# Transformer layer: layer norm, causal attention and top-two mixture of experts

A Trainium2 kernel in raw Bass, and a series of changes to it. Each change is traced through the code, then its result is given.

The kernel runs five hand-written instruction streams, one per engine, ordered only by semaphores. `vec` and `pool` normalise the batches into `xn`, `act` and `pe` transpose them, and `pe` computes gate logits and V into `bank[0]` to `bank[3]`, with `act` or `vec` copying each result out. `k_and_q` then produces k in `bank[0]` and q in `bank[1]` per batch, `act` copies them into `qkf`, and they are split into bf16 parts while `vec` runs the routing as a `chain` counted on `route`. Attention walks quads of heads in half-steps through the rings `U` and `W`: `vec` forms the products, diagonal blocks are masked and counted on `w_mask`, the squares are counted on `r_ready`, and `pe` accumulates in `bank[3]`. The expert network follows on rows that `pool` scatters by indirect DMA.

## The inputs

The reference program's inputs, by name, type and shape:

~~~text
L0_attn_x: float32 [4, 1024, 128]
L0_attn_W_attn: float32 [128, 384]
L0_attn_b_attn: float32 [384]
L0_attn_W_proj: float32 [128, 128]
L0_attn_b_proj: float32 [128]
L0_attn_score_gain: float32 []
L0_ffn_gate_w: float32 [128, 8]
L0_ffn_gate_b: float32 [8]
L0_ffn_w1: float32 [8, 128, 256]
L0_ffn_b1: float32 [8, 256]
L0_ffn_w2: float32 [8, 128, 256]
L0_ffn_b2: float32 [8, 256]
L0_ffn_wg: float32 [8, 256, 256]
L0_ffn_bg: float32 [8, 256]
L0_ffn_w3: float32 [8, 256, 128]
L0_ffn_b3: float32 [8, 128]
~~~

## The kernel

This version passes the check below. Parts that the changes do not touch are left out, as marked.

~~~python
from contextlib import ExitStack
import concourse.bass as bass
from concourse import mybir
F32 = mybir.dt.float32
BF16 = mybir.dt.bfloat16
I32 = mybir.dt.int32
ALU = mybir.AluOpType
ACT = mybir.ActivationFunctionType
AX = mybir.AxisListType.X
P = 128
LN_EPS = 1e-5
SMALL = 1e-6
HUGE = 1e30
TINY = 1e-37
HALF = 512
TERMS = ((0, 3, 0), (3, 5, 1), (5, 6, 2))
NK = 6
VW = 10
SUM_R, SUM_U = 8, 9
def wait(engine, semaphore, value):
    if isinstance(value, int) and value <= 0:
        return
    engine.wait_ge(semaphore, value)
def layer_kernel(nc, x, w_attn, b_attn, w_proj, b_proj, score_gain, gate_w, gate_b,
                 w1, b1, w2, b2, wg, bg, w3, b3, out):
    B, T, C = x.shape
    E, _, F = w1.shape
    H = 16
    D = C // H
    N = B * T
    NT = N // P
    TB = T // P
    assert C == P and D == 8 and F == 2 * P
    TOPK = 2
    NX = -(-(N * TOPK + E * (P - 1)) // P)
    NX += -NX % 4
    XW = C + 2
    NQ = B * H // 4
    CH = T // HALF
    STEPS = [(c, j) for c in range(CH) for j in range(TB) if P * j < HALF * (c + 1)]
    NS = len(STEPS)
    NH = 2 * NS
    LOW = [max(0, P * j - HALF * c) for c, j in STEPS]
    DIAG = [P * j >= HALF * c for c, j in STEPS]
    ND = 2 * sum(DIAG)
    masks_to = lambda y: y // NH * ND + sum(DIAG[z // 2] for z in range(y % NH + 1))
    PIECES, MCOLS = [], TB - 1
# ... lines 48 to 63 left out
    NP = len(PIECES)
    ENDS = [max(k for k in range(NS) if STEPS[k][0] == c) for c in range(CH)]
    LAST = [2 * max(k for k in range(NS) if STEPS[k][0] == c) + 1 for c in range(CH)]
    PLAN = ["V", "VA", "V", "VA", "V", "VA", "VA", "VA", "", "V", "", "", "V", "", "", "",
            "V", "VA", "V", "VA", "V", "VA", "VA", "VA"]
    PIECE_OF = [(h, e) for h in range(NH) for e in PLAN[h]]
    assert len(PIECE_OF) == NP
    R_POOL = {1, 3, 5, 7, 8, 10, 12, 14, 17, 19, 21, 23}
    RLAG, AVLAG = 2, 5
    NU, NW = 8, 8
    NSLOT, NPB = 5, 2
    QUAD_SLOTS = -(-4 * NS // NSLOT) * NSLOT
    slot_of = lambda n: n % (4 * NS) % NSLOT
    def slot_free(n):
        q, k = divmod(n, 4 * NS)
        v = q * QUAD_SLOTS + k - NSLOT
        return v // QUAD_SLOTS * 4 * NS + min(v % QUAD_SLOTS + 1, 4 * NS)
    def pieces_done(m, engine):
        q, k = divmod(m, NP)
        return q * sum(e == engine for _, e in PIECE_OF) + sum(e == engine for _, e in PIECE_OF[:k + 1])
    NE = B - 1
    MID = NQ // 2 - 1
    def by_pool(i, y):
        if isinstance(i, int) and (i == 0 and y < POOL_FROM or i > 0 and y < 0):
            return False
        return y % NH in R_POOL
    POOL_FROM = 2 * NH - 16
    DRAIN = ((0, 1), (2, 3), (4, 5))
    ROUTE_M, ROUTE_PLACES, ROUTE_STEPS = 13, 30, 33
    ctx = ExitStack()
    with ctx:
        def sb(name, shape, dt=F32):
            return ctx.enter_context(nc.sbuf_tensor(name, shape, dt))
        def sem(name):
            return ctx.enter_context(nc.semaphore(name))
        def dram(name, shape, dt=F32):
            return nc.dram_tensor(name, shape, dt, kind="Internal").ap()
# ... lines 101 to 109 left out
        ones = sb("ones", [P, P])
        causal = sb("causal", [P, P])
        usel = sb("usel", [P, VW])
        iota8 = sb("iota8", [P, E])
        iota_t = sb("iota_t", [P, NT])
        iota_x = sb("iota_x", [P, NX + 4])
        wa = sb("wa", [P, 3 * C])
        wgate = sb("wgate", [P, E])
        wp = sb("wp", [P, C])
        bq = sb("bq", [P, 1])
        bq_s = sb("bq_s", [P, 1])
        bv = sb("bv", [P, C])
        sel = sb("sel", [P, TB, C])
        bgate = sb("bgate", [P, E])
# ... lines 124 to 138 left out
        w12, wgs, w3s, b12, bgs, b3s = [weights.enter_context(nc.sbuf_tensor(name, shape, F32)) for name, shape in (
# ... lines 140 to 143 left out
        x_t = weights.enter_context(nc.sbuf_tensor("x_t", [P, NT, C], F32))
        qkf = x_t[:, :, :].rearrange("p n c -> p (n c)").rearrange("p (a s t) -> p a s t", a=2, s=2)
        early = weights.enter_context(ExitStack())
        xnb = [early.enter_context(nc.sbuf_tensor(f"xnb{i}", [P, TB, C], F32)) for i in range(2)]
        xnT = [early.enter_context(nc.sbuf_tensor(f"xnT{i}", [P, T], F32)) for i in range(2)]
        vb = [early.enter_context(nc.sbuf_tensor(f"vb{i}", [P, 4, TB, 4, VW], F32)) for i in range(2)]
        xnT_all = early.enter_context(nc.sbuf_tensor("xnT_all", [P, B, T], F32))
        early.close()
        parts = [weights.enter_context(nc.sbuf_tensor(f"parts{b}", [P, 2, 3, T], BF16)) for b in (0, 2)]
        weights.enter_context(nc.sbuf_tensor("rest_of_vb", [P, 2 * (TB * C + T + 4 * TB * 4 * VW) - 6 * T], F32))
        parts.append(weights.enter_context(nc.sbuf_tensor("parts3", [P, 2, 3, T], BF16)))
# ... lines 155 to 160 left out
        bank = [ctx.enter_context(nc.psum_tensor(f"bank{i}", [P, 2, HALF], F32)) for i in range(4)]
        c_pool, c_vec = sem("constants_pool"), sem("constants_vec")
        w_in, w_ffn = sem("small_weights_in"), sem("ffn_weights_in")
        x_in, w_late = [sem("x_in0"), sem("x_in1")], sem("late_weights_in")
        xn_ready = [sem("xn_ready_vec"), sem("xn_ready_pool")]
        s_gain = sem("gain_sign")
        ln_v, ln_s = sem("ln_vector"), sem("ln_sqrt")
        xnb_ready, tr_done, xnT_ready = sem("xnb_ready"), sem("xn_transposed"), sem("xnT_ready")
        xnT_kept = sem("xnT_kept")
        q_mm, k_mm, v_mm, g_mm = sem("q_mm"), sem("k_mm"), sem("v_mm"), sem("gate_mm")
        qk_f = sem("qk_float_ready")
        v_ev, lg_ev, k_mean, m_mm = sem("v_evacuated"), sem("logits_evacuated"), sem("k_mean"), sem("k_mean_mm")
        part_a, part_b = sem("part_rounded"), sem("second_part_rounded_vec")
        part_v, part_p = [[sem(f"{n}_{e}") for e in ("pool", "vec")] for n in ("part_rest", "last_part_rounded")]
        part_out = [sem(f"parts_stored{b}") for b in range(B)]
        v_out = [sem("v_stored0"), sem("v_stored1")]
# ... lines 177 to 195 left out
        B_POOL = 2
# ... lines 197 to 200 left out
        def tmp(name, shape, dt=F32):
            return phase.enter_context(nc.sbuf_tensor(name, shape, dt))
# ... lines 203 to 215 left out
        phase.enter_context(nc.sbuf_tensor("before_rest", [P, NU * 2 * HALF], F32))
# ... lines 217 to 220 left out
        U = [tmp(f"U{i}", [P, 2, HALF]) for i in range(NU)]
        W = [tmp(f"W{i}", [P, 2, HALF]) for i in range(NW)]
# ... lines 223 to 226 left out
        QS = [tmp(f"QS{i}", [P, 2, T], BF16) for i in range(2)]
        KS = [tmp(f"KS{i}", [P, 4, T], BF16) for i in range(2)]
        VS = [tmp(f"VS{i}", [P, TB, 4, VW]) for i in range(2)]
# ... lines 230 to 242 left out
        phase.close()
        x_v = x.rearrange("b (t p) c -> p (b t) c", p=P)
        out_v = out.rearrange("b (t p) c -> p (b t) c", p=P)
        flat = [bk[:, :, :].rearrange("p a n -> p (a n)") for bk in bank]
        row = lambda v: v.rearrange("(a n) -> a n", a=1)
        s_q = s_d.rearrange("k (q g) t -> q k g t", g=4)
        v_bias = bv[:, :].unsqueeze(1).to_broadcast([P, TB, C])
        qk_q = qk_d.rearrange("s (q hh r d) k t -> s q r (d k) hh t", hh=2, r=2, d=D)
        def rows_of(ap, n):
            return ap.to_broadcast([P, n])
        score = lambda n: bank[slot_of(n) // 2][:, slot_of(n) % 2, :]
        piece = lambda m: bank[2 + m % NPB][:, 1, :]
        def piece_sums(engine, bs, to, quads):
            for e in "VA":
                engine.wait_ge(p_used[e], pieces_done(NP * quads - 1, e))
            by_n = msum[:, :, :, :].rearrange("p (b q) g n -> p n b (q g)", b=B)
            for n in range(TB):
                if n == TB - 1:
                    engine.memset(to[:, :, :, n], 0.0).then_inc(m_row, 1)
                elif TB - 1 + n < MCOLS:
                    engine.tensor_tensor(to[:, :, :, n], by_n[:, n, bs, :], by_n[:, TB - 1 + n, bs, :], ALU.add).then_inc(m_row, 1)
                else:
                    engine.tensor_copy(to[:, :, :, n], by_n[:, n, bs, :]).then_inc(m_row, 1)
        rounds = [x for b in range(B + 1) for x in ((b, 0), (b - 1, 1)) if 0 <= x[0] < B and x[0] < B - 2 * x[1]]
        rounded = lambda b, n, s: 2 * rounds.index((b, n)) + 2 - s
        def take_off(engine, b, s, n):
            e, par = divmod(b, 2)
            if n == 0:
                engine.wait_ge(part_a, rounded(b, 0, s))
                if e:
                    engine.wait_ge(part_p[0], 2 * par + 2 - s)
                engine.tensor_tensor(rest[par][:, s, :], qkf[:, par, s, :], parts[b][:, s, 0, :], ALU.subtract).then_inc(part_v[e], 1)
            else:
                engine.wait_ge(part_b if e else part_a, 2 * par + 2 - s if e else rounded(b, 1, s))
                engine.wait_ge(part_v[e], 2 * par + 2 - s)
                engine.tensor_tensor(parts[b][:, s, 2, :], rest[par][:, s, :], parts[b][:, s, 1, :],
                                     ALU.subtract).then_inc(part_p[e], 1)
        def experts(engine, t):
            at = 4 * (t - 1) if not isinstance(t, int) or t else 0
            return nc.values_load_multi_w_load_instructions(
                te[0:1, at:at + 8] if isinstance(at, int) else te[0:1, bass.ds(at, 8)], engines=[engine],
                min_val=0, max_val=E - 1, skip_runtime_bounds_check_because="te is a minimum with E - 1")[1]
        block = ctx.enter_context(nc.Block())
        @block.sync
        def _(sp):
# ... lines 288 to 292 left out
            for k in range(4):
                sp.dma_start(empty_rows[:, :, k, :], xt4[:, k:k + 1, :].to_broadcast([P, NX // 4, XW])).then_inc(z_out, 16)
            with sp.Fori(0, B // 2) as i:
                for par in range(2):
                    sp.wait_ge(v_ev, i * 2 + par + 3)
                    for hq in range(4):
                        sp.dma_start(v_d[i * 8 + par * 4 + hq].rearrange("p t n -> p (t n)"),
                                     vb[par][:, hq].rearrange("p t g n -> p (t g n)")).then_inc(v_out[par], 16)
            def load_quad(q, par):
                for r in range(2):
                    rows = slice(64 * r, 64 * r + NK * D)
                    sp.dma_start(QS[par][rows, :, :], qk_q[0, q, r]).then_inc(qk_in[par], 16)
                    sp.dma_start(KS[par][rows, r::2, :], qk_q[1, q, r]).then_inc(qk_in[par], 16)
                sp.dma_start(VS[par][:, :, :, :].rearrange("p t g n -> p t (g n)"), v_d[q]).then_inc(qk_in[par], 16)
            def store_quad(q, i, par):
                sp.wait_ge(acc_ev, (q + 1) * CH)
                for k, at in enumerate((SUM_R, SUM_U)):
                    sp.dma_start(s_q[q, k], yq[par][at::32, :, :].rearrange("g c n -> g (c n)")).then_inc(s_out[par], 16)
                for g in range(4):
                    sp.dma_start(y_d[q * 4 + g], yq[par][32 * g:32 * g + D, :, :].rearrange("p c n -> p (c n)"),
                                 ).then_inc(y_out[par], 16)
            for b in range(B):
                of_b = parts[b]
                for n in range(3):
                    for s in (1, 0):
                        if n < 2:
                            wait(sp, *((part_a, rounded(b, n, s)) if n == 0 or b < B // 2 else (part_b, 2 * (b % 2) + 2 - s)))
                        else:
                            sp.wait_ge(part_p[b // 2], 2 * (b % 2) + 2 - s)
# ... lines 322 to 332 left out
            def next_quad(i, par):
                store_quad(i * 2 + par, i, par)
                sp.wait_ge(u_used, i * (2 * NH) + (par + 1) * NH)
                load_quad(i * 2 + (par + 2), par)
# ... lines 337 to 354 left out
            def ffn_sp(i, k):
                wait(sp, f["tx"], i - 3)
                sp.dma_start(xt[k][:, :], xs_t[i]).then_inc(fx[k], 16)
            for i in range(8):
                ffn_sp(i, i % 4)
            def load_y(b):
                sp.dma_start(yT[b][:, :], y_d[b * H:(b + 1) * H].rearrange("h d t -> (h d) t")).then_inc(y_in[b], 16)
            def ffn_tiles_sp(lo, hi):
                with sp.Fori(lo, hi) as t:
                    for k in range(4):
                        ffn_sp(t * 4 + k, k)
# ... lines 366 to 413 left out
            def store(lo, hi):
                sp.dma_start(out_v[:, lo:hi, :], xr[:, lo:hi, :]).then_inc(res_out, 16)
# ... lines 416 to 425 left out
        def _(pool):
# ... lines 427 to 457 left out
            for par in range(2):
                pool.memset(QS[par][:, :, :], 0.0).then_inc(c_pool, 1)
                pool.memset(KS[par][:, :, :], 0.0).then_inc(c_pool, 1)
            for n in range(2):
                for b in range(2):
                    for s in (1, 0):
                        take_off(pool, b, s, n)
            pool.wait_ge(z_out, 16 * 4)
            pool.wait_ge(route, ROUTE_STEPS)
            for k in range(TOPK):
                wait(pool, xs_out, 16 * k * NT)
# ... lines 469 to 472 left out
                for t in range(NT):
                    pool.indirect_dma_start(xs_d, bass.IndirectOffsetOnAxis(pos[:, k, t:t + 1], 0),
                                            xn_row[:, t, :], None).then_inc(xs_out, 16)
            def attention_pool(i, first, drain, start=0):
                for x in range(start, 2 * NH):
                    if not drain and DIAG[x % NH // 2]:
                        pool.wait_ge(w_done, i * (4 * NH) + 2 * (x + 1))
                        pool.tensor_tensor(W[x % NW][:, :, 0:P], W[x % NW][:, :, 0:P],
                                           causal[:, :].unsqueeze(1).to_broadcast([P, 2, P]),
                                           ALU.mult).then_inc(w_mask, 1)
                    y = x - 1
                    if (y < start and first) or (y >= 0 and drain) or not by_pool(i, y):
# ... lines 485 to 490 left out
                    pool.tensor_tensor(W[y % NW][:, :, 0:w], W[y % NW][:, :, 0:w], W[y % NW][:, :, 0:w],
                                       ALU.mult).then_inc(r_ready[y % NW], 1)
            pool.wait_ge(w_mask, masks_to(POOL_FROM - 1))
            attention_pool(0, True, False, POOL_FROM)
            with pool.Fori(1, MID) as i:
# ... lines 496 to 499 left out
            def x_and_bias(b):
                pool.wait_ge(x_again, 16)
                pool.wait_ge(w_late, 48)
                some = xr[:, b * TB:(b + 1) * TB, :]
                pool.tensor_tensor(some, some, bp[:, :].unsqueeze(1).to_broadcast([P, TB, C]), ALU.add).then_inc(res_x, 1)
            def times_scale(b):
                pool.wait_ge(y_in[b], 16)
                pool.wait_ge(sc_in[b], 16)
                pool.tensor_tensor(yT[b][:, :], yT[b][:, :], scale[b][:, :], ALU.mult).then_inc(yn_ready, 1)
            beside = [(4 + 2 * b, x_and_bias, b) for b in range(NE)] + [(10 + 2 * b, times_scale, b) for b in range(NE)]
            beside.append((16, x_and_bias, B - 1))
            done = 0
            for until, work, b in beside + [(NX // 4, None, 0)]:
                with pool.Fori(done, until) as t:
                    for k in range(4):
                        pool.wait_ge(f["wy"], (t * 4 + k + 1) * 2)
                        pool.tensor_tensor(gate_p[:, bass.ds(t * 4 + k, 1)], ones[:, 0:1], ones[:, 0:1], ALU.mult)
                        pool.indirect_dma_start(ys_d, bass.IndirectOffsetOnAxis(row_to[k][:, :], 0),
                                                yb[k][:, :], None).then_inc(fy[k], 16)
                if work:
                    work(b)
# ... lines 521 to 524 left out
            for b in range(B_POOL):
                tiles = slice(b * TB, (b + 1) * TB)
                pool.wait_ge(gathered[b], 16 * TOPK)
                for k in range(TOPK):
                    wait(pool, res_p, b * TOPK + k)
                    pool.tensor_tensor(xr[:, tiles, :], xr[:, tiles, :], gat[:, k, tiles, :], ALU.add).then_inc(res_p, 1)
        @block.scalar
        def _(act):
            act.dma_start(wa[:, :], w_attn).then_inc(w_in, 16)
            act.dma_start(gain[:, :], rows_of(score_gain, 1)).then_inc(w_in, 16)
            act.dma_start(bq[:, :], b_attn[0:C].rearrange("(p a) -> p a", a=1)).then_inc(w_in, 16)
            act.dma_start(bv[:, :], rows_of(row(b_attn[2 * C:3 * C]), C)).then_inc(w_in, 16)
            act.dma_start(wgate[:, :], gate_w).then_inc(w_in, 16)
            act.dma_start(bgate[:, :], rows_of(row(gate_b), E)).then_inc(w_late, 16)
            act.dma_start(wp[:, :], w_proj).then_inc(w_late, 16)
            act.dma_start(bp[:, :], rows_of(row(b_proj), C)).then_inc(w_late, 16)
            act.wait_ge(ln_v, 3 * B + 1)
            act.activation(lnw[:, 1, :], lnw[:, 0, :], ACT.Sqrt).then_inc(ln_s, 1)
            act.wait_ge(w_in, 16 * 5)
            act.activation(gsign[:, 0:1], gain[:, :], ACT.Sign).then_inc(s_gain, 1)
            act.activation(gsign[:, 1:2], gain[:, :], ACT.Abs).then_inc(s_gain, 1)
# ... lines 546 to 548 left out
            with act.Fori(0, B // 2) as i:
                for par in range(2):
                    act.wait_ge(xn_ready[par], i * (1 + par) + (1 + par))
                    act.copy(xnb[par][:, :, :], xn[:, bass.ds(i * 2 * TB + par * TB, TB), :]).then_inc(xnb_ready, 1)
                for par in range(2):
                    act.wait_ge(tr_done, i * 2 + par + 1)
                    act.activation(xnT[par][:, :], flat[par], ACT.Identity,
                                   accum_out=ksum[:, bass.ds(i * 2 + par, 1)]).then_inc(xnT_ready, 1)
                for par in range(2):
                    act.wait_ge(g_mm, i * 2 + par + 1)
                    act.copy(logit[:, bass.ds(i * 2 * TB + par * TB, TB), :].rearrange("p t e -> p (t e)"),
                             bank[par][:, 0, 0:TB * E]).then_inc(lg_ev, 1)
                for par in range(2):
                    act.wait_ge(xnT_ready, i * 2 + par + 1)
                    act.copy(xnT_all[:, bass.ds(i * 2 + par, 1), :].rearrange("p a t -> p (a t)"),
                             xnT[par][:, :]).then_inc(xnT_kept, 1)
            for b, n in rounds:
                par = b % 2
                if (b, n) == (B - 1, 0):
                    act.wait_ge(route, ROUTE_PLACES)
                    act.activation(rs[:, 5, :], rs[:, 4, :], ACT.Exp).then_inc(r_exp, 1)
                if n == 0:
                    act.wait_ge(m_mm, b + 1)
                    act.activation(k_off[:, par:par + 1], bank[2][:, 0, 0:1], ACT.Copy, scale=-1.0 / T).then_inc(k_mean, 1)
                    act.wait_ge(k_mm, b + 1)
                    act.wait_ge(k_mean, b + 1)
                    act.activation(qkf[:, par, 1, :], flat[0], ACT.Identity, bias=k_off[:, par:par + 1]).then_inc(qk_f, 1)
                    act.wait_ge(q_mm, b + 1)
                    act.activation(qkf[:, par, 0, :], flat[1], ACT.Identity,
                                   scale=gsign[:, 0:1], bias=bq_s[:, 0:1]).then_inc(qk_f, 1)
                    for stored in v_out:
                        act.wait_ge(stored, 64 * min(b, B // 2) + 1)
                for s in (1, 0):
                    if n == 0:
                        act.wait_ge(qk_f, 2 * b + 4 - s)
                    else:
                        act.wait_ge(part_v[b // 2], 2 * par + 2 - s)
                    act.copy(parts[b][:, s, n, :], rest[par][:, s, :] if n else qkf[:, par, s, :]).then_inc(part_a, 1)
            act.wait_ge(route, ROUTE_STEPS)
            def attention_act(i, first, drain, xs=range(2 * NH)):
                for x in xs:
# ... lines 590 to 616 left out
                    if z % NH in LAST and not ((z < 0 and first) or (z >= 0 and drain)):
# ... lines 618 to 621 left out
                        if not (isinstance(q, int) and q < 2):
                            act.wait_ge(y_out[z // NH % 2], 64 * (i + z // NH // 2) + z // NH % 2)
                            act.wait_ge(s_out[z // NH % 2], 32 * (i + z // NH // 2) + z // NH % 2)
                        act.copy(yq[z // NH % 2][:, STEPS[z % NH // 2][0], :], bank[3][:, 0, :]).then_inc(acc_ev, 1)
            def msum_at(q, g, col):
                return msum[:, q, g, col:col + 1] if isinstance(q, int) else msum[:, bass.ds(q, 1), g, col]
# ... lines 628 to 630 left out
            def ffn_act(i, par, lo, hi):
                o = 1 - par
                if lo >= 0 and hi > 0:
                    act.wait_ge(f["tx"], i + 1)
                    wait(act, f["mx"], i - 1)
                    act.copy(xT[par][:, :], bank[0][:, 0, 0:P]).then_inc(f["cx"], 1)
                if lo >= 2 and hi > -2:
                    act.wait_ge(f["tz"], i - 1)
                    wait(act, f["mg"], i - 3)
                    act.copy(zT[par][:, :, :].rearrange("p a n -> p (a n)"), bank[1][:, 0, 0:F]).then_inc(f["cz"], 1)
                if lo >= 3 and hi > -3:
                    act.wait_ge(f["bg"], i - 2)
                    wait(act, f["ts"], i - 4)
                    act.activation(sg[o][:, :], gb[o][:, :], ACT.Silu).then_inc(f["sl"], 1)
                if lo >= 4 and hi > -4:
                    act.wait_ge(f["ts"], i - 3)
                    wait(act, f["my"], i - 5)
                    act.copy(sT[par][:, :, :].rearrange("p a n -> p (a n)"), bank[2][:, 0, 0:F]).then_inc(f["cs"], 1)
            for i in range(8):
                if i < len(DRAIN):
# ... lines 651 to 661 left out
        def _(pe):
            pe.wait_ge(c_pool, 13)
            pe.wait_ge(w_in, 16 * 5)
            with pe.Fori(0, B // 2) as i:
                for par in range(2):
                    pe.wait_ge(xnb_ready, i * 2 + par + 1)
                    for t in range(TB):
                        last = pe.transpose(flat[par][:, t * P:(t + 1) * P], xnb[par][:, t, :], ident[:, :])
                    last.then_inc(tr_done, 1)
                for par in range(2):
                    pe.wait_ge(xnT_ready, i * 2 + par + 1)
                    for t in range(TB):
                        last = pe.matmul(bank[par][:, 0, t * E:(t + 1) * E], xnT[par][:, t * P:(t + 1) * P], wgate[:, :],
                                         start=True, stop=True)
                    last.then_inc(g_mm, 1)
                for par in range(2):
                    pe.wait_ge(v_ev, i * 2 + par + 1)
                    for t in range(TB):
                        last = pe.matmul(flat[2 + par][:, t * P:(t + 1) * P], xnT[par][:, t * P:(t + 1) * P],
                                         wa[:, 2 * C:3 * C], start=True, stop=True)
                    last.then_inc(v_mm, 1)
            def k_and_q(b):
                pe.wait_ge(xnT_kept, b + 1)
                for s, done in ((1, k_mm), (0, q_mm)):
                    pe.wait_ge(qk_f, b * 2 + 2 - s)
                    if s == 1:
                        pe.matmul(bank[2][:, 0, 0:1], wa[:, C:2 * C], ksum[:, bass.ds(b, 1)],
                                  start=True, stop=True).then_inc(m_mm, 1)
                    for c in range(CH):
                        last = pe.matmul(bank[1 - s][:, c, :], wa[:, s * C:(s + 1) * C],
                                         xnT_all[:, bass.ds(b, 1), c * HALF:(c + 1) * HALF].rearrange("p a t -> p (a t)"),
                                         start=True, stop=True)
                    last.then_inc(done, 1)
            pe.wait_ge(v_ev, B + 2)
            pe.wait_ge(lg_ev, B)
            k_and_q(0)
            k_and_q(1)
            pe.wait_ge(route, ROUTE_M)
            m_all = rt[4][:, :, :].rearrange("p t e -> p (t e)")
            pe.matmul(bank[3][:, 0, 0:NT * E], tri[:, :], m_all, start=True, stop=True).then_inc(r_mm, 1)
            pe.matmul(bank[3][:, 1, 0:NT * E], ones[:, :], m_all, start=True, stop=True).then_inc(r_mm, 1)
            with pe.Fori(2, B) as b:
                k_and_q(b)
            def attention_pe(i, first, drain, xs=range(2 * NH)):
                for x in xs:
                    par, h = divmod(x, NH)
                    if not drain:
                        c, j = STEPS[h // 2]
                        lo, p = LOW[h // 2], h % 2
                        if h == 0:
                            pe.wait_ge(qk_in[par], (i + 1) * (16 * 5))
                        for r in range(2):
                            wait(pe, w_done, i * (4 * NH) + slot_free(2 * x + r))
                            pe.matmul(score(2 * x + r)[:, 0:HALF - lo], KS[par][:, 2 * p + r, P * j:P * (j + 1)],
                                      QS[par][:, p, HALF * c + lo:HALF * (c + 1)], start=True, stop=True).then_inc(s_ready, 1)
                    for m, (at_h, e) in enumerate(PIECE_OF):
                        if not drain and at_h == h:
                            before = PIECE_OF[m - NPB][1]
                            wait(pe, p_used[before], i * pieces_done(2 * NP - 1, before)
                                 + pieces_done(par * NP + m - NPB, before))
                            at = 0
                            for g, n, k, w, _ in PIECES[m]:
                                last = pe.matmul(piece(m)[:, at:at + w], QS[par][:, g // 2, P * n:P * (n + 1)],
                                                 KS[par][:, g, k:k + w], start=True, stop=True)
                                at += w
                            last.then_inc(p_ready, 1)
                    y, z = x - AVLAG, x - AVLAG - 1
                    has_r = not ((y < 0 and first) or (y >= 0 and drain))
                    has_u = not ((z < 0 and first) or (z >= 0 and drain))
                    if has_r:
                        pe.wait_ge(r_ready[y % NW], i * (2 * NH // NW) + (y // NW + 1))
                    if has_u and z % NH not in LAST:
                        average(z, U[z % NU], True).then_inc(u_used, 1)
                    if has_r:
                        if STEPS[y % NH // 2][1] == 0 and y % 2 == 0:
                            wait(pe, acc_ev, i * (2 * CH) + (y // NH * CH + STEPS[y % NH // 2][0]))
                        average(y, W[y % NW], False).then_inc(r_used, 1)
                        if y % NH in LAST:
                            average(y, U[y % NU], True).then_inc(u_used, 1)
            def average(y, src, of_u):
                c, j = STEPS[y % NH // 2]
                lo = LOW[y % NH // 2]
                for r in range(2):
                    g = y % 2 * 2 + r
                    last = pe.matmul(bank[3][32 * g:32 * g + VW, 0, lo:HALF],
                                     usel[:, :] if of_u else VS[y // NH % 2][:, j, g, :], src[:, r, 0:HALF - lo],
                                     start=(j == 0 and not of_u), stop=(y % NH // 2 in ENDS and of_u),
                                     skip_group_check=True)
                return last
            pe.wait_ge(route, ROUTE_STEPS)
            pe.wait_ge(qk_f, 2 * B + 2)
            attention_pe(0, True, False)
# ... lines 754 to 806 left out
            def ffn_tiles_pe(lo, hi):
                with pe.Fori(lo, hi) as t:
                    es = experts(mybir.EngineType.PE, t)
                    for k in range(4):
                        ffn_pe(t * 4 + k, t, k, 9, 1, lambda back: es[k - back + 5])
# ... lines 812 to 849 left out
        def _(vec):
            vec.memset(usel[:, :], 0.0).then_inc(c_vec, 1)
            vec.memset(msum[:, :, :, :], 0.0).then_inc(c_vec, 1)
            for par in range(2):
                vec.memset(vb[par][:, :, :, :, :], 0.0).then_inc(c_vec, 1)
            vec.wait_ge(c_vec, 4)
            vec.memset(usel[:, SUM_U:SUM_U + 1], 1.0).then_inc(c_vec, 1)
            for par in range(2):
                vec.memset(vb[par][:, :, :, :, SUM_R], 1.0).then_inc(v_out[par], 1)
                vec.memset(gate_v[:, :], 0.0).then_inc(v_ev, 1)
                vec.wait_ge(v_ev, par + 1)
                vec.memset(rest[par][:, 0, 0:1], 0.0).then_inc(qk_f, 1)
            for n, stored in enumerate((y_out, s_out)):
                vec.memset(k_off[:, n:n + 1], 0.0).then_inc(stored[1], 1)
            with vec.Fori(0, B // 2) as i:
                for par in range(2):
                    first = i * 2 * TB + par * TB
                    vec.wait_ge(x_in[par], i * 16 + 16)
                    for t in range(TB):
                        last = vec.bn_stats(st[:, t, :], x_t[:, bass.ds(first + t, 1), :].rearrange("p a c -> p (a c)"))
                    last.then_inc(ln_v, 1)
                    vec.wait_ge(ln_v, i * 6 + 3 * par + 1)
                    vec.memset(gate_v[:, :], 0.0)
                    for t in range(TB):
                        last = vec.bn_aggr(mvb[:, t, :], st[:, t, :])
                    last.then_inc(ln_v, 1)
                    vec.wait_ge(ln_v, i * 6 + 3 * par + 2)
                    vec.tensor_copy(mv[:, bass.ds(first, TB), :], mvb[:, :, :]).then_inc(ln_v, 1)
            vec.wait_ge(ln_v, 3 * B)
            vec.tensor_scalar(lnw[:, 0, :], mv[:, :, 1], LN_EPS, None, ALU.add).then_inc(ln_v, 1)
            vec.wait_ge(ln_s, 1)
            vec.reciprocal(lnw[:, 2, :], lnw[:, 1, :]).then_inc(ln_v, 1)
            vec.wait_ge(ln_v, 3 * B + 2)
            vec.tensor_tensor(lnw[:, 3, :], lnw[:, 0, :], lnw[:, 2, :], ALU.mult).then_inc(ln_v, 1)
            vec.wait_ge(ln_v, 3 * B + 3)
            vec.tensor_tensor(lnw[:, 4, :], lnw[:, 3, :], lnw[:, 1, :], ALU.add).then_inc(ln_v, 1)
            vec.wait_ge(ln_v, 3 * B + 4)
            vec.reciprocal(lnw[:, 2, :], lnw[:, 4, :]).then_inc(ln_v, 1)
            vec.wait_ge(ln_v, 3 * B + 5)
            vec.tensor_scalar(lnw[:, 3, :], lnw[:, 2, :], 2.0, None, ALU.mult).then_inc(ln_v, 1)
            vec.wait_ge(ln_v, 3 * B + 6)
            vec.tensor_copy(lnw[:, 4, :], mv[:, :, 0]).then_inc(ln_v, 1)
            vec.wait_ge(ln_v, 3 * B + 7)
            with vec.Fori(0, B // 2) as i:
                for t in range(TB):
                    at = bass.ds(i * 2 * TB + t, 1)
                    last = vec.tensor_scalar(xn[:, at, :].rearrange("p a c -> p (a c)"),
                                             x_t[:, at, :].rearrange("p a c -> p (a c)"),
                                             lnw[:, 4, at], lnw[:, 3, at], ALU.subtract, ALU.mult)
                last.then_inc(xn_ready[0], 1)
            vec.wait_ge(w_in, 16 * 5)
            with vec.Fori(0, B // 2) as i:
                for par in range(2):
                    vec.wait_ge(v_mm, i * 2 + par + 1)
                    vec.wait_ge(v_out[par], i * 64 + 1)
                    for hq in range(4):
                        heads = lambda ap: ap[:, :, hq * 4 * D:(hq + 1) * 4 * D].rearrange("p t (g d) -> p t g d", d=D)
                        last = vec.tensor_tensor(vb[par][:, hq, :, :, 0:D], heads(flat[2 + par].rearrange("p (t c) -> p t c", c=C)),
                                                 heads(v_bias), ALU.add)
                    last.then_inc(v_ev, 1)
            steps = [0]
            def chain(*instructions):
                steps[0] += 1
                instructions[-1].then_inc(route, 1)
                vec.wait_ge(route, steps[0])
            by_e = lambda v: v.unsqueeze(2).to_broadcast([P, NT, E])
            e_of = iota8[:, :].unsqueeze(1).to_broadcast([P, NT, E])
            vec.wait_ge(c_pool, 13)
            vec.wait_ge(lg_ev, B)
            vec.wait_ge(w_late, 48)
            chain(vec.tensor_tensor(logit[:, :, :], logit[:, :, :], bgate[:, :].unsqueeze(1).to_broadcast([P, NT, E]), ALU.add))
            chain(vec.tensor_reduce(rs[:, 0, :], logit[:, :, :], AX, ALU.max))
            chain(vec.tensor_tensor(rt[0][:, :, :], logit[:, :, :], by_e(rs[:, 0, :]), ALU.is_equal))
            chain(vec.tensor_tensor(rt[1][:, :, :], rt[0][:, :, :], e_of, ALU.mult))
            chain(vec.tensor_reduce(rs[:, 1, :], rt[1][:, :, :], AX, ALU.min))
            chain(vec.tensor_tensor(rt[2][:, :, :], e_of, by_e(rs[:, 1, :]), ALU.is_equal))
            chain(vec.scalar_tensor_tensor(rt[0][:, :, :], rt[2][:, :, :], -HUGE, logit[:, :, :], ALU.mult, ALU.add))
# ... lines 927 to 929 left out
            chain(vec.tensor_reduce(rs[:, 3, :], rt[3][:, :, :], AX, ALU.min))
            chain(vec.tensor_tensor(rt[5][:, :, :], e_of, by_e(rs[:, 3, :]), ALU.is_equal),
                  vec.tensor_tensor(rs[:, 4, :], rs[:, 2, :], rs[:, 0, :], ALU.subtract))
            chain(vec.tensor_tensor(rt[4][:, :, :], rt[2][:, :, :], rt[5][:, :, :], ALU.add))
            assert steps[0] == ROUTE_M, steps
            vec.wait_ge(r_mm, 2)
            total = bank[3][:, 1, 0:NT * E].rearrange("p (t e) -> p t e", e=E)
            chain(vec.tensor_copy(rt[0][:, :, :], total))
            a, b_ = rt[0], rt[1]
            k = 1
            while k < NT:
                chain(vec.tensor_copy(b_[:, 0:k, :], a[:, 0:k, :]),
                      vec.tensor_tensor(b_[:, k:, :], a[:, k:, :], a[:, 0:NT - k, :], ALU.add))
                a, b_, k = b_, a, 2 * k
            upto, free = a, b_
            rank = bank[3][:, 0, 0:NT * E].rearrange("p (t e) -> p t e", e=E)
            chain(vec.tensor_tensor(rc[:, :, :], upto[:, NT - 1, :].unsqueeze(2).to_broadcast([P, E, NT]),
                                    iota_t[:, :].unsqueeze(1).to_broadcast([P, E, NT]), ALU.is_gt),
                  vec.tensor_tensor(rt[3][:, :, :], rank, upto[:, :, :], ALU.add))
            chain(vec.tensor_reduce(rce[:, 0, :], rc[:, :, :], AX, ALU.add),
                  vec.tensor_tensor(free[:, :, :], rt[3][:, :, :], total, ALU.subtract))
            a, k = 0, 1
# ... lines 952 to 968 left out
            def parts_of(b):
                for s in (1, 0):
                    take_off(vec, b, s, 0)
                for s in (1, 0):
                    vec.wait_ge(part_v[1], 2 * (b % 2) + 2 - s)
                    vec.tensor_copy(parts[b][:, s, 1, :], rest[b % 2][:, s, :]).then_inc(part_b, 1)
                for s in (1, 0):
                    take_off(vec, b, s, 1)
# ... lines 977 to 984 left out
            def attention_vec(i, masks=0):
                def mask(x):
                    if 0 <= x < masks and DIAG[x % NH // 2]:
                        vec.wait_ge(w_done, i * (4 * NH) + 2 * (x + 1))
                        vec.tensor_tensor(W[x % NW][:, :, 0:P], W[x % NW][:, :, 0:P],
                                          causal[:, :].unsqueeze(1).to_broadcast([P, 2, P]), ALU.mult).then_inc(w_mask, 1)
                for x in range(2 * NH):
                    par, h = divmod(x, NH)
# ... lines 993 to 1005 left out
                    for r in range(2):
                        vec.wait_ge(u_ready, i * (4 * NH) + (2 * x + r + 1))
                        vec.scalar_tensor_tensor(W[x % NW][:, r, 0:w], score(2 * x + r)[:, 0:w], 0.0,
                                                 U[x % NU][:, r, 0:w], ALU.max, ALU.mult).then_inc(w_done, 1)
                    mask(x - 1)
                mask(2 * NH - 1)
# ... lines 1012 to 1052 left out
            def ffn_tiles_vec(lo, hi):
                with vec.Fori(lo, hi) as t:
                    es = experts(mybir.EngineType.DVE, t)
                    for k in range(4):
                        ffn_vec(t * 4 + k, t, k, 9, 1, lambda back: es[k - back + 5])
# ... lines 1058 to 1115 left out
_INS = ["L0_attn_x", "L0_attn_W_attn", "L0_attn_b_attn", "L0_attn_W_proj", "L0_attn_b_proj", "L0_attn_score_gain",
        "L0_ffn_gate_w", "L0_ffn_gate_b", "L0_ffn_w1", "L0_ffn_b1", "L0_ffn_w2", "L0_ffn_b2", "L0_ffn_wg",
        "L0_ffn_bg", "L0_ffn_w3", "L0_ffn_b3"]
def kernel(**inputs):
# ... lines 1120 to 1124 left out
    for name in _INS:
# ... lines 1126 to 1129 left out
        args.append(nc.dram_tensor("in_" + name, a.shape, mybir.dt.from_np(a.dtype), kind="ExternalInput").ap())
    shape = np.asarray(inputs["L0_attn_x"]).shape
    args.append(nc.dram_tensor("out", shape, F32, kind="ExternalOutput").ap())
# ... lines 1133 to 1136 left out
~~~

## The check

Each version is built for the chip and then run in the instruction-level simulator with its race detector on. The run must end, and the outputs must be finite and agree with the reference within bounds. A version can fail by a data race (a PSUM bank conflict among them), a semaphore race, a deadlock, NaN or inf, wrong values, a read of memory that it has not written, or a refusal by the build. The simulator fills memory that was never written with NaN and refuses most reads of bytes that still belong to an earlier tile.

## Change 1, to the kernel above

~~~diff
--- before.py
+++ after.py
@@ -113,8 +113,7 @@
         iota8 = sb("iota8", [P, E])
         iota_t = sb("iota_t", [P, NT])
         iota_x = sb("iota_x", [P, NX + 4])
-        wa = sb("wa", [P, 3 * C])
-        wgate = sb("wgate", [P, E])
+        wa = sb("wa", [P, 3 * C + E])
         wp = sb("wp", [P, C])
         bq = sb("bq", [P, 1])
         bq_s = sb("bq_s", [P, 1])
@@ -167,7 +166,7 @@
         ln_v, ln_s = sem("ln_vector"), sem("ln_sqrt")
         xnb_ready, tr_done, xnT_ready = sem("xnb_ready"), sem("xn_transposed"), sem("xnT_ready")
         xnT_kept = sem("xnT_kept")
-        q_mm, k_mm, v_mm, g_mm = sem("q_mm"), sem("k_mm"), sem("v_mm"), sem("gate_mm")
+        q_mm, k_mm, v_mm = sem("q_mm"), sem("k_mm"), sem("v_mm")
         qk_f = sem("qk_float_ready")
         v_ev, lg_ev, k_mean, m_mm = sem("v_evacuated"), sem("logits_evacuated"), sem("k_mean"), sem("k_mean_mm")
         part_a, part_b = sem("part_rounded"), sem("second_part_rounded_vec")
@@ -246,6 +245,11 @@
         flat = [bk[:, :, :].rearrange("p a n -> p (a n)") for bk in bank]
         row = lambda v: v.rearrange("(a n) -> a n", a=1)
         s_q = s_d.rearrange("k (q g) t -> q k g t", g=4)
+        VG = C + E
+        in_bank = HALF // VG
+        v_banks = lambda par: [(t, min(in_bank, TB - t), (bank[par][:, 0, :], bank[par][:, 1, :], bank[2][:, par, :])[t // in_bank])
+                               for t in range(0, TB, in_bank)]
+        v_tiles = lambda at, n: at[:, 0:n * VG].rearrange("p (t c) -> p t c", c=VG)
         v_bias = bv[:, :].unsqueeze(1).to_broadcast([P, TB, C])
         qk_q = qk_d.rearrange("s (q hh r d) k t -> s q r (d k) hh t", hh=2, r=2, d=D)
         def rows_of(ap, n):
@@ -530,11 +534,11 @@
                     pool.tensor_tensor(xr[:, tiles, :], xr[:, tiles, :], gat[:, k, tiles, :], ALU.add).then_inc(res_p, 1)
         @block.scalar
         def _(act):
-            act.dma_start(wa[:, :], w_attn).then_inc(w_in, 16)
+            act.dma_start(wa[:, 0:3 * C], w_attn).then_inc(w_in, 16)
             act.dma_start(gain[:, :], rows_of(score_gain, 1)).then_inc(w_in, 16)
             act.dma_start(bq[:, :], b_attn[0:C].rearrange("(p a) -> p a", a=1)).then_inc(w_in, 16)
             act.dma_start(bv[:, :], rows_of(row(b_attn[2 * C:3 * C]), C)).then_inc(w_in, 16)
-            act.dma_start(wgate[:, :], gate_w).then_inc(w_in, 16)
+            act.dma_start(wa[:, 3 * C:], gate_w).then_inc(w_in, 16)
             act.dma_start(bgate[:, :], rows_of(row(gate_b), E)).then_inc(w_late, 16)
             act.dma_start(wp[:, :], w_proj).then_inc(w_late, 16)
             act.dma_start(bp[:, :], rows_of(row(b_proj), C)).then_inc(w_late, 16)
@@ -555,9 +559,10 @@
                     act.activation(xnT[par][:, :], flat[par], ACT.Identity,
                                    accum_out=ksum[:, bass.ds(i * 2 + par, 1)]).then_inc(xnT_ready, 1)
                 for par in range(2):
-                    act.wait_ge(g_mm, i * 2 + par + 1)
-                    act.copy(logit[:, bass.ds(i * 2 * TB + par * TB, TB), :].rearrange("p t e -> p (t e)"),
-                             bank[par][:, 0, 0:TB * E]).then_inc(lg_ev, 1)
+                    act.wait_ge(v_mm, i * 2 + par + 1)
+                    for t, n, at in v_banks(par):
+                        last = act.copy(logit[:, bass.ds(i * 2 * TB + (par * TB + t), n), :], v_tiles(at, n)[:, :, C:VG])
+                    last.then_inc(lg_ev, 1)
                 for par in range(2):
                     act.wait_ge(xnT_ready, i * 2 + par + 1)
                     act.copy(xnT_all[:, bass.ds(i * 2 + par, 1), :].rearrange("p a t -> p (a t)"),
@@ -665,20 +670,16 @@
             with pe.Fori(0, B // 2) as i:
                 for par in range(2):
                     pe.wait_ge(xnb_ready, i * 2 + par + 1)
+                    pe.wait_ge(v_ev, i * 2 + par + 1)
                     for t in range(TB):
                         last = pe.transpose(flat[par][:, t * P:(t + 1) * P], xnb[par][:, t, :], ident[:, :])
                     last.then_inc(tr_done, 1)
                 for par in range(2):
                     pe.wait_ge(xnT_ready, i * 2 + par + 1)
-                    for t in range(TB):
-                        last = pe.matmul(bank[par][:, 0, t * E:(t + 1) * E], xnT[par][:, t * P:(t + 1) * P], wgate[:, :],
-                                         start=True, stop=True)
-                    last.then_inc(g_mm, 1)
-                for par in range(2):
-                    pe.wait_ge(v_ev, i * 2 + par + 1)
-                    for t in range(TB):
-                        last = pe.matmul(flat[2 + par][:, t * P:(t + 1) * P], xnT[par][:, t * P:(t + 1) * P],
-                                         wa[:, 2 * C:3 * C], start=True, stop=True)
+                    for t, n, at in v_banks(par):
+                        for k in range(n):
+                            last = pe.matmul(at[:, k * VG:(k + 1) * VG], xnT[par][:, (t + k) * P:(t + k + 1) * P],
+                                             wa[:, 2 * C:3 * C + E], start=True, stop=True)
                     last.then_inc(v_mm, 1)
             def k_and_q(b):
                 pe.wait_ge(xnT_kept, b + 1)
@@ -902,10 +903,11 @@
                 for par in range(2):
                     vec.wait_ge(v_mm, i * 2 + par + 1)
                     vec.wait_ge(v_out[par], i * 64 + 1)
-                    for hq in range(4):
-                        heads = lambda ap: ap[:, :, hq * 4 * D:(hq + 1) * 4 * D].rearrange("p t (g d) -> p t g d", d=D)
-                        last = vec.tensor_tensor(vb[par][:, hq, :, :, 0:D], heads(flat[2 + par].rearrange("p (t c) -> p t c", c=C)),
-                                                 heads(v_bias), ALU.add)
+                    heads = lambda ap, hq: ap[:, :, hq * 4 * D:(hq + 1) * 4 * D].rearrange("p t (g d) -> p t g d", d=D)
+                    for t, n, at in v_banks(par):
+                        for hq in range(4):
+                            last = vec.tensor_tensor(vb[par][:, hq, t:t + n, :, 0:D], heads(v_tiles(at, n), hq),
+                                                     heads(v_bias[:, 0:n, :], hq), ALU.add)
                     last.then_inc(v_ev, 1)
             steps = [0]
             def chain(*instructions):
~~~

The change appends the gate weights to `wa` and computes V and the gate logits in one matmul per tile, laid out by `v_banks`. Two things are to be checked: whether each bank is overwritten only after both `act`'s logit copies and `vec`'s V sums have read it, and whether `v_banks` and `v_tiles` give the writer and both readers the same columns, each tile inside one bank.

Before the loops `vec` raises `v_ev` to 2, and each V sum adds 1. The transposes into `flat[par]` now wait for `v_ev` at `i * 2 + par + 1`, so pass 1 needs 3 and 4, which means both V sums of pass 0. They also wait for `xnb_ready`, raised by copies that stand behind the logit copies on `act`'s strict FIFO queue. Overwriting is ordered against both readers.

With `E` 8, as the name of `iota8` tells, `VG` is 128 + 8 = 136 and `in_bank` is 3, so the 8 tiles split into 3, 3 and 2. Three tiles fill 408 of a bank's 512 columns. The writer uses `at[:, k * VG:(k + 1) * VG]`; the readers take columns 0 to 127 and `C:VG` through `v_tiles`. The layout agrees.

What remains is reader against reader. `act` starts its logit copies on `v_mm` at `i * 2 + par + 1`, and `vec` starts its sums on the same count plus `v_out[par]`, raised by `vec` and by stores. Neither waits for the other, and both begin with `bank[par][:, 0, :]` on all partitions. By the Trainium skill's PSUM page two such reads collide, so the first group is a race.

Verdict: it fails with a data race.

Result: the version failed with a data race.

~~~text
PsumBankConflict: PSUM bank conflict (core 0): DVE READ(bank0) and the earlier Activation READ(bank0) both use PSUM bank 0, partitions 0-31, and nothing orders them: the earlier instruction is Activation instruction #17 and engine DVE is only synchronized with Activation instructions through #15. Two engines may not access one 2048-byte PSUM bank within the same 32-partition quadrant at the same time, reads included and whether or not their bytes overlap (here partitions 0-127 on Activation and 0-127 on DVE): the bank is one single-ported RAM per partition and the hardware does not arbitrate. On trn2 the NEFF runs to completion and NRT reports TRAINIUM_NC_ERROR_TYPE_PSUM_COLLISION (NRT_EXEC_COMPLETED_WITH_ERR, code 1004), a colliding read can return corrupted data and a colliding Activation or DVE write is mostly dropped; measured for every pairing of a PE write, an Activation read or write and a DVE read or write in one block, clean across quadrants and across banks. Order the two with a semaphore wait, or put them on different banks. (neuron-cc's scheduler fences such pairs, in a pass concourse does not run; Tile serializes the accesses to each PSUM bank.)
[cut]
~~~

## Change 2, to the kernel above

~~~diff
--- before.py
+++ after.py
@@ -888,15 +888,19 @@
             vec.wait_ge(ln_v, 3 * B + 5)
             vec.tensor_scalar(lnw[:, 3, :], lnw[:, 2, :], 2.0, None, ALU.mult).then_inc(ln_v, 1)
             vec.wait_ge(ln_v, 3 * B + 6)
-            vec.tensor_copy(lnw[:, 4, :], mv[:, :, 0]).then_inc(ln_v, 1)
+            vec.tensor_scalar(lnw[:, 4, :], mv[:, :, 0], 1.0, None, ALU.mult).then_inc(ln_v, 1)
             vec.wait_ge(ln_v, 3 * B + 7)
-            with vec.Fori(0, B // 2) as i:
+            with vec.Fori(0, B) as b:
                 for t in range(TB):
-                    at = bass.ds(i * 2 * TB + t, 1)
+                    at = bass.ds(b * TB + t, 1)
                     last = vec.tensor_scalar(xn[:, at, :].rearrange("p a c -> p (a c)"),
                                              x_t[:, at, :].rearrange("p a c -> p (a c)"),
                                              lnw[:, 4, at], lnw[:, 3, at], ALU.subtract, ALU.mult)
-                last.then_inc(xn_ready[0], 1)
+                last.then_inc(ln_v, 1)
+            for par in range(2):
+                vec.memset(QS[par][:, :, :], 0.0).then_inc(c_vec, 1)
+                vec.memset(KS[par][:, :, :], 0.0).then_inc(c_vec, 1)
+            vec.memset(gate_v[:, :], 0.0).then_inc(c_vec, 1)
             vec.wait_ge(w_in, 16 * 5)
             with vec.Fori(0, B // 2) as i:
                 for par in range(2):
~~~

The change has `vec` normalise all `B` batches into `xn`, count them on `ln_v`, and clear `QS` and `KS`. Two things are to be checked: whether `xn_ready[0]` still reaches the values for which `act` waits before it copies `xn`, and whether `vec`'s writes to `xn`, `QS` and `KS` are ordered against every write of the same bytes by `pool`.

`act.wait_ge(xn_ready[par], i * (1 + par) + (1 + par))` needs 1 on `xn_ready[0]` in its first pass. That semaphore is built as `sem("xn_ready_vec")`, and the removed `last.then_inc(xn_ready[0], 1)` was its increment; the new loop counts on `ln_v`. `act` therefore parks before its first copy of `xn`. That alone would be a deadlock, but one shows only when nothing can move, and `vec` does not wait for `act` here.

The old index `i * 2 * TB + t` kept `vec` to the even batches. The odd ones reach `act` through `xn_ready[1]`, which is `sem("xn_ready_pool")`, at two counts per pass: those tiles are written by `pool`. The new index `b * TB + t` enters them at `b` = 1. Before that write `vec` waits on `c_vec`, `v_ev`, `x_in`, `ln_v` and `ln_s`, none of which is behind `pool`'s writes. Two engines write the same bytes of `xn` in no order, which is a data race.

The clears of `QS` and `KS` repeat the fault, since `pool` clears both. They follow the loop, so `xn` is met first.

Verdict: it fails with a data race.

Result: the version failed with a data race.

~~~text
RaceCondition: Single-core race (core 0)
WRITE(xn_row) without proper synchronization with prior op WRITE(xn_row) which is Pool instruction #20, but this WRITE is only synchronized with Pool instructions through #4.
Prior Instruction I-694 :  PL TensorTensor out=[dt.float32@xn_row_set:R[Pool_tmp_689][[4160, 128], [130, 8], [1, 128]]] in=[dt.float32@xn_row_set:R[Pool_tmp_689][[4160, 128], [130, 8], [1, 128]], dt.float32@lnw_set:R[Pool_tmp_699][[160, 128], [1, 8], [0, 128]]] op=AluOpType.mult  update:S[xn_ready_pool]++1
[cut]
~~~

## Change 3, to the kernel above

~~~diff
--- before.py
+++ after.py
@@ -87,7 +87,7 @@
         if isinstance(i, int) and (i == 0 and y < POOL_FROM or i > 0 and y < 0):
             return False
         return y % NH in R_POOL
-    POOL_FROM = 2 * NH - 16
+    POOL_FROM = 2 * NH - 8
     DRAIN = ((0, 1), (2, 3), (4, 5))
     ROUTE_M, ROUTE_PLACES, ROUTE_STEPS = 13, 30, 33
     ctx = ExitStack()
~~~

The change moves `POOL_FROM`, the step at which `pool` joins the first attention pass, from `2 * NH - 16` to `2 * NH - 8`. Two things are to be checked: whether each diagonal block of `W` in that pass is still masked exactly once and counted on `w_mask`, and whether each `W` is still squared by exactly one engine with its increment of `r_ready`.

`flat[par]` fills `xnT[par]`, so T is 1024, NS is 12 and NH is 24; `POOL_FROM` moves from 32 to 40. Steps 32 to 39 are half-steps 8 to 15 of the second quad, with `c` 1 and `j` 0 to 3, where `DIAG` is false. The call of `attention_vec` for that pass is left out, but `pool.wait_ge(w_mask, masks_to(POOL_FROM - 1))` needs it to mask the diagonal steps below 40, which are 16 and 8, and those are the same ones as below 32. `pool` starts at 40 and masks 40 to 47. The sum is 32, or `2 * ND`, each step once, and `masks_to(39)` is 16 + 8 = 24, exactly what `vec` counts.

`by_pool` and `pool`'s start both read `POOL_FROM`. In pass 0 the steps 32, 34, 36 and 38 now get False, the answer that 8, 10, 12 and 14 already get there, and `pe` receives `r_ready` for those. For `x` = 40, `y < start and first` skips 39. `pool` then squares 41, 43 and 45. Step 47 comes as `y` = -1 of the next pass, where `i` is a register and -1 % 24 = 23 is in `R_POOL`. `pe` counts increments per slot of `r_ready`, whichever engine gives them.

Verdict: it passes the check.

Result: the version passed the check.

## Change 4, to the kernel above

~~~diff
--- before.py
+++ after.py
@@ -698,8 +698,8 @@
             k_and_q(1)
             pe.wait_ge(route, ROUTE_M)
             m_all = rt[4][:, :, :].rearrange("p t e -> p (t e)")
-            pe.matmul(bank[3][:, 0, 0:NT * E], tri[:, :], m_all, start=True, stop=True).then_inc(r_mm, 1)
-            pe.matmul(bank[3][:, 1, 0:NT * E], ones[:, :], m_all, start=True, stop=True).then_inc(r_mm, 1)
+            pe.matmul(bank[1][:, 0, 0:NT * E], tri[:, :], m_all, start=True, stop=True).then_inc(r_mm, 1)
+            pe.matmul(bank[1][:, 1, 0:NT * E], ones[:, :], m_all, start=True, stop=True).then_inc(r_mm, 1)
             with pe.Fori(2, B) as b:
                 k_and_q(b)
             def attention_pe(i, first, drain, xs=range(2 * NH)):
@@ -897,6 +897,7 @@
                                              x_t[:, at, :].rearrange("p a c -> p (a c)"),
                                              lnw[:, 4, at], lnw[:, 3, at], ALU.subtract, ALU.mult)
                 last.then_inc(xn_ready[0], 1)
+            vec.wait_ge(w_late, 48)
             vec.wait_ge(w_in, 16 * 5)
             with vec.Fori(0, B // 2) as i:
                 for par in range(2):
~~~

The change sends the two routing matmuls to `bank[1]` and adds an earlier `w_late` wait on `vec`. Two things are to be checked: whether `total` and `rank` read the region that the matmuls counted by `r_mm` write, and whether `act` has copied the q of `k_and_q(1)` from `bank[1]` into `qkf` before those matmuls overwrite it.

The matmuls counted by `r_mm` now write columns `0:NT * E` of both halves of `bank[1]`. `total` and `rank` still name `bank[3]`, whose last writer before them is the V matmul into `flat[2 + par]` with `par` 1. After `vec.wait_ge(r_mm, 2)` the chain would therefore take V for expert counts, which is a fault of values. The added `w_late` wait is harmless: three loads bring 48, and `act` issues them ahead of its own waits.

`k_and_q(1)` puts q of batch 1 into both halves of `bank[1]`. `act` copies `flat[1]` into `qkf` after `q_mm` reaches 2, and that copy raises `qk_f` from 5 to 6. On `pe` the last wait on `qk_f` ahead of the routing matmuls is the one inside `k_and_q(1)`, for 4, which covers only batch 0. Next comes `pe.wait_ge(route, ROUTE_M)`, and `vec` reaches 13 from the logits without that copy.

So the first routing matmul can write `bank[1]` before or during `act`'s read. It overwrites q and shares a bank and quadrants with the reader. The race ends the run before any value is compared.

Verdict: it fails with a data race.

Result: the version failed with a data race.

~~~text
PsumBankConflict: PSUM bank conflict (core 0): Activation READ(bank1) and the earlier PE WRITE(bank1) both use PSUM bank 2, partitions 0-31, and nothing orders them: the earlier instruction is PE instruction #107 and engine Activation is only synchronized with PE instructions through #106. Two engines may not access one 2048-byte PSUM bank within the same 32-partition quadrant at the same time, reads included and whether or not their bytes overlap (here partitions 0-127 on PE and 0-127 on Activation): the bank is one single-ported RAM per partition and the hardware does not arbitrate. On trn2 the NEFF runs to completion and NRT reports TRAINIUM_NC_ERROR_TYPE_PSUM_COLLISION (NRT_EXEC_COMPLETED_WITH_ERR, code 1004), a colliding read can return corrupted data and a colliding Activation or DVE write is mostly dropped; measured for every pairing of a PE write, an Activation read or write and a DVE read or write in one block, clean across quadrants and across banks. Order the two with a semaphore wait, or put them on different banks. (neuron-cc's scheduler fences such pairs, in a pass concourse does not run; Tile serializes the accesses to each PSUM bank.)
[cut]
~~~

## Change 5, to the kernel above

~~~diff
--- before.py
+++ after.py
@@ -695,12 +695,11 @@
             pe.wait_ge(v_ev, B + 2)
             pe.wait_ge(lg_ev, B)
             k_and_q(0)
-            k_and_q(1)
             pe.wait_ge(route, ROUTE_M)
             m_all = rt[4][:, :, :].rearrange("p t e -> p (t e)")
             pe.matmul(bank[3][:, 0, 0:NT * E], tri[:, :], m_all, start=True, stop=True).then_inc(r_mm, 1)
             pe.matmul(bank[3][:, 1, 0:NT * E], ones[:, :], m_all, start=True, stop=True).then_inc(r_mm, 1)
-            with pe.Fori(2, B) as b:
+            with pe.Fori(1, B) as b:
                 k_and_q(b)
             def attention_pe(i, first, drain, xs=range(2 * NH)):
                 for x in xs:
~~~

The change moves the second batch's `k_and_q` from before the routing matmuls into the loop after them. Two things are to be checked: whether `vec` can bring `route` to `ROUTE_M` without any result of batch 1's `k_and_q`, and whether the waits on `xnT_kept` and `qk_f` and the slices of `ksum` and `xnT_all` are right when the loop starts at 1.

`vec` enters the chain through `c_pool`, `lg_ev` at `B` and `w_late` at 48. The logits are raised on `lg_ev` by `act`'s first loop, which ends before `rounds`. Ten of the thirteen steps to `ROUTE_M` are printed, working on `logit`, `bgate`, `rt`, `rs` and `iota8`; none of them waits for `qk_f`, `k_mm` or `q_mm`. So `route` reaches 13 while `act` stands at `act.wait_ge(m_mm, b + 1)` for batch 1. `pe` then issues the two `r_mm` matmuls into `bank[3]` and enters the loop, which waits for nothing on `route`.

The loop makes `B - 1` trips. At `b` = 1 it needs `xnT_kept` at 2, and `act`'s first loop gives `B`. `qk_f` begins at 2 from `vec`'s two memsets and batch 0 takes it to 3 and 4, just what `b * 2 + 2 - s` asks for k and q. At 3, `act` has read `bank[0]` and the mean in `bank[2]`; at 4, `bank[1]`. `bass.ds(b, 1)` selects column 1 of `ksum` and batch 1 of `xnT_all`, as the constant did. `bank[3]` is not written by `k_and_q`, so the routing sums stay whole.

Verdict: it passes the check.

Result: the version passed the check.
